# A change to a kernel

A Trainium2 kernel in raw Bass. Each change is traced through the code before it is run; then its result is given, and at the end why.

## The inputs

From the reference program:

~~~python
kernel_name = 'mk_flamingo_gated_d1_seqx_r2_16b317'
~~~

The reference program's inputs, by name, type and shape:

~~~text
x: float32 [16, 256, 1024]
ctx_1024: float32 [16, 256, 512]
mask_Bx1x2048_ff1: float32 [16, 1, 1024]
mask_Bx1x1024_ff1: float32 [16, 1, 512]
g_xattn: float32 [1]
g_ffn: float32 [1]
L0_xattn_wq: float32 [256, 256]
L0_xattn_bq: float32 [256]
L0_xattn_wk: float32 [256, 256]
L0_xattn_bk: float32 [256]
L0_xattn_wv: float32 [256, 256]
L0_xattn_bv: float32 [256]
L0_xattn_wo: float32 [256, 256]
L0_xattn_bo: float32 [256]
L0_xattn_gamma: float32 [256]
L0_xattn_beta: float32 [256]
L0_ffn_w1: float32 [1024, 1024]
L0_ffn_w3: float32 [1024, 1024]
L0_ffn_w2: float32 [1024, 1024]
L0_ffn_wr: float32 [8, 1024]
~~~

## The kernel

This version passes the check below. Parts that the changes do not touch are left out, as marked.

~~~python
from contextlib import ExitStack
import concourse.bass as bass
from concourse import mybir
ALU = mybir.AluOpType
ACT = mybir.ActivationFunctionType
AX = mybir.AxisListType
F32 = mybir.dt.float32
F16 = mybir.dt.float16
I32 = mybir.dt.int32
U32 = mybir.dt.uint32
RMAX = bass.bass_isa.ReduceOp.max
P = 128
NB = 16
S = 256
T = 1024
TC = 512
HD = 32
NE = 8
CH = S // P
TT = T // P
CT = TC // P
PAIRS = NB // 2
TOK = 2 * S
FT = T // P
KT = TOK // P
GROUPS = FT + 2 * KT
# ... lines 27 to 38 left out
def build(nc, a, out):
# ... lines 40 to 44 left out
    def need(eng, s, count):
        if isinstance(count, int) and count <= 0:
            return
        eng.wait_ge(s, count)
    def first_pair(j):
        return isinstance(j, int) and j == 0
    with ctx:
# ... lines 52 to 59 left out
        h1_hi = sb("h1_hi", [P, FT, TOK], F16)
        h1_lo = sb("h1_lo", [P, FT, TOK], F16)
# ... lines 62 to 67 left out
        ya = sb("ya", [P, CH, TC])
        y_hi = [x_hi[:, b, 0, :].rearrange("p (c t) -> p c t", c=CH) for b in range(2)]
        y_lo = [x_hi[:, b, 1, :].rearrange("p (c t) -> p c t", c=CH) for b in range(2)]
        ub = sb("ub", [P, 2, 2048])
        qk = [ub[:, b, :].rearrange("p (t n) -> p t n", t=CT) for b in range(2)]
# ... lines 73 to 75 left out
        act_t = sb("act_t", [P, 2, TOK])
        h2_hi = sb("h2_hi", [P, 2, TOK], F16)
        h2_lo = sb("h2_lo", [P, 2, TOK], F16)
# ... lines 79 to 83 left out
        bo_b = sb("bo_b", [P, S])
# ... lines 85 to 93 left out
        mtab = sb("mtab", [P, PAIRS, 56])
        mcur = sb("mcur", [P, 56])
        m1c = mcur[:, 0:16].rearrange("p (b t) -> p b t", b=2)
        m2c = mcur[:, 16:32].rearrange("p (b t) -> p b t", b=2)
        m2s = mcur[:, 32:48].rearrange("p (b t) -> p b t", b=2)
        mcc = mcur[:, 48:56].rearrange("p (b t) -> p b t", b=2)
        minus = sb("minus", [P, 8])
# ... lines 101 to 106 left out
        co = sb("co", [P, 4, 2])
# ... lines 108 to 115 left out
        ysc = sb("ysc", [P, 2, 4])
# ... lines 117 to 123 left out
        pspare = sb("pspare", [P, 1])
# ... lines 125 to 139 left out
        names = """y_in mrow_in w1a_in w1b_in w3a_in w3b_in small_in
# ... lines 141 to 143 left out
            mcur_set ln1_stat ln1_mv ln1_var ln1_rstd ln1_coef xs_ready xhi_ready xlo_ready mtmp_step xpre_ready
            y_max y_all y_clamp y_bits y_scale y_hi_set y_split
            qk_mm qk_evac q_ready sc_mm sm_copy sm_max sm_sub sm_exp sm_sum sm_rec s_ready
            t1_mm t1_evac mt_mm mt_hi mt_lo cb_mm cb_evac
            ub_part ub_ready e_mm e_xt u_ready u_stat cn_mv cn_var cn_rstd cn_mask cn_coef v_ready
# ... lines 149 to 153 left out
        sm = {n: sem(n) for n in names}
# ... lines 155 to 159 left out
        msk = act_t[:, 0, 0:P]
        mskc = act_t[0:NB * CT, 0, P:2 * P]
        vrow = act_t[0:6, 0, 2 * P:3 * P]
        vcol = act_t[:, 1, 0:6]
        graw = act_t[:, 1, 8:10]
        smalls = [(wn[:, 2 * n:2 * n + 2, :], a[w].rearrange("(c p) n -> p c n", p=P))
                  for n, w in enumerate(("wq", "wk", "wv", "wo"))]
        smalls += [(wrs, a["wr"]), (msk, a["mask"].rearrange("q o (t p) -> (q o t) p", p=P)),
                   (mskc, a["mask_cond"].rearrange("q o (t p) -> (q o t) p", p=P)),
                   (qkb_b[:, 0:S], a["bq"].partition_broadcast(P)), (qkb_b[:, S:2 * S], a["bk"].partition_broadcast(P)),
                   (bo_b[:, :], a["bo"].partition_broadcast(P)),
# ... lines 171 to 178 left out
        def _(sp):
            def load_x(j):
                for b in range(2):
                    need(sp, out_done[b], 16 * j)
                    need(sp, sm["xs2_ready"], 2 * j + b - 1)
                    sp.dma_start(xa[b], xd[2 * j + b]).then_inc(x_in[b], 16)
            def load_y(q):
                need(sp, sm["y_split"], q)
                sp.dma_start(ya[:, :, :], yd[q]).then_inc(sm["y_in"], 16)
            def load_mask(q):
                need(sp, sm["xpre_ready"], q)
                sp.dma_start(mrow[:, :], a["mask"][q, 0, :].partition_broadcast(P)).then_inc(sm["mrow_in"], 16)
            def store(j):
                for b in range(2):
                    q = 2 * j + b
                    need(sp, sm["x2_ready"], 4 * q + 4)
# ... lines 195 to 227 left out
        def _(pool):
            pool.memset(ident[:, :], 0.0)
            pool.memset(nhalf[:, :], -0.5)
            pool.memset(minus[:, :], -1.0)
# ... lines 232 to 240 left out
            def coefs(q, mvt, cot, n, eps, scale, what, used, mask=None):
                s_mv, s_var, s_rstd, s_coef = (sm[what + x] for x in ("_mv", "_var", "_rstd", "_coef"))
                pool.wait_ge(s_mv, q + 1)
                if used is not None:
                    need(pool, *used)
                pool.tensor_tensor(cot[:, 1, 0:n], mvt[:, 0:n, 0], minus[:, 0:n], ALU.mult)
                pool.tensor_scalar(cot[:, 0, 0:n], mvt[:, 0:n, 1], eps, scale ** -2, ALU.add, ALU.mult)\
                    .then_inc(s_var, 1)
                pool.wait_ge(s_var, q + 1)
                if mask is None:
                    pool.tensor_tensor(cot[:, 2, 0:n], cot[:, 0, 0:n], nhalf[:, 0:n], ALU.pow).then_inc(s_rstd, 1)
                else:
# ... lines 253 to 255 left out
                    pool.tensor_tensor(cot[:, 2, 0:n], cot[:, 4, 0:n], mask, ALU.mult).then_inc(s_rstd, 1)
                pool.wait_ge(s_rstd, q + 1)
                pool.tensor_tensor(cot[:, 3, 0:n], cot[:, 1, 0:n], cot[:, 2, 0:n], ALU.mult).then_inc(s_coef, 1)
# ... lines 259 to 281 stand in the diff
                            pool.wait_ge(sm["mrow_in"], 16 * (q + 1))
                            pool.wait_ge(sm["gcol_set"], 1)
                            need(pool, sm["xpre_ready"], q)
                        else:
                            pool.wait_ge(sm["mtmp_step"], 7 * q + 2 * n)
                        pool.tensor_tensor(mtmp[:, :], mrow[:, h], gcol[:, 1, c:c + 1].broadcast_to([P, TC]), ALU.mult)\
                            .then_inc(sm["mtmp_step"], 1)
# ... lines 289 to 296 stand in the diff
                    coefs(q, mv2, co2, CH, EPS, XS, "ln2", (sm["xs2_ready"], q))
            ln1(0)
            ln1(1)
            coefs(0, mvc, coc, 8, EPS, 1.0, "ws", None)
# ... lines 301 to 307 stand in the diff
                for s in range(STAGES):
                    attention(i + 1, s)
        @block.tensor
        def _(pe):
            def prepare():
# ... lines 313 to 315 left out
                pe.transpose(fbk[0][:, P:P + NB * CT], mskc, ident[0:NB * CT, 0:NB * CT])
# ... lines 317 to 328 left out
            def weight(i):
# ... lines 330 to 336 left out
                need(pe, sm["w_lo"], i - 3 if i < 16 else i - 1)
# ... lines 338 to 341 left out
            def project(q, b, t):
                if t == 0:
                    pe.wait_ge(sm["y_split"], q + 1)
                if b == 0:
                    need(pe, sm["xt_lo_set"], 4 * q - 3 + t)
                elif t == 2:
                    pe.wait_ge(sm["sm_copy"], q)
                n = 0
                for c in range(CH):
                    for left, right in ((y_hi, wqk_hi), (y_hi, wqk_lo), (y_lo, wqk_hi)):
                        mm = pe.matmul(att[t][:, :], left[b][:, c, P * t:P * t + P], right[:, c, :],
                                       start=n == 0, stop=n == 5)
                        n += 1
                mm.then_inc(sm["qk_mm"], 1)
            def scores(q, b):
                pe.wait_ge(sm["q_ready"], CT * (q + 1))
                for g in range(CH):
                    for t in range(CT):
                        mm = pe.matmul(att[2][:, P * g:P * g + P], qk[b][:, t, P * g:P * g + P],
                                       qk[b][:, t, S + P * g:S + P * g + P], start=t == 0, stop=t == CT - 1)
                mm.then_inc(sm["sc_mm"], 1)
            def out_times_scores(q, b):
                pe.wait_ge(sm["s_ready"], q + 1)
                if b == 1:
                    pe.wait_ge(sm["cb_evac"], q)
                for g in range(CH):
                    mm = pe.matmul(att[3][:, S * g:S * g + S], sblk[:, b, g, :], wo_t[:, g, :], start=True, stop=True)
                mm.then_inc(sm["t1_mm"], 1)
            def times_value(q, b):
                pe.wait_ge(sm["t1_evac"], q + 1)
                need(pe, *((sm["sm_copy"], q + 2) if b == 0 else (sm["mt_lo"], q)))
                for c in range(CH):
                    for g in range(CH):
                        mm = pe.matmul(att[2][:, S * c:S * c + S], wv_n[:, g, P * c:P * c + P], t1[:, g, :],
                                       start=g == 0, stop=g == CH - 1)
                mm.then_inc(sm["mt_mm"], 1)
                for g in range(CH):
                    mm = pe.matmul(att[3][:, 0:S], bv_b[:, g, :], t1[:, g, :], start=g == 0, stop=g == CH - 1)
                mm.then_inc(sm["cb_mm"], 1)
            def long_product(q, b, t):
# ... lines 382 to 384 left out
                if t >= 4 or b == 1:
                    need(pe, sm["u_ready"], TT * q + t - 3)
                elif t >= 2:
# ... lines 388 to 398 left out
            def attention_back(q, b, n):
                pe.wait_ge(sm["v_ready"], TT * q + 4 * (n % 2) + 4)
                if b == 1:
                    need(pe, sm["x2_ready"], 4 * q + n - 3)
                else:
                    need(pe, sm["u_ready"], TT * (q + 1) + 5 + n)
# ... lines 405 to 408 left out
            def tokens_transposed(q, b, n):
                if n == 0:
                    pe.wait_ge(sm["xs2_ready"], q + 1)
                if b == 1:
                    need(pe, sm["xt_lo_set"], 4 * q + n - 3)
                else:
                    need(pe, sm["x2_ready"], 4 * (q + 1) + n + 1)
                for r in range(4):
                    t, c = 2 * n + r // 2, r % 2
                    mm = pe.transpose(att[n][:, P * r:P * r + P], xs[b][:, c, P * t:P * t + P], ident[:, :])
# ... lines 419 to 435 stand in the diff
                elif s in (12, 14) and d % 2 == 0:
                    b = (s - 12) // 2
                    tokens_transposed(2 * j + b, b, d // 2)
            def ffn(j, g, d):
                if g == GROUPS:
                    j, g = j + 1, 0
                bk = fbk[g % 2]
                if d == 0 and g == 0:
                    need(pe, sm["z_used"], GROUPS * j - 1)
                if d == 0 and g > 1:
                    need(pe, sm["z_used"], GROUPS * j + g - 1)
# ... lines 447 to 452 left out
                else:
                    if g == FT:
                        pe.wait_ge(sm["h_lo"], GROUPS * j + d + 1)
                    k, f = (g - FT) // 2, slice(TOK * (g % 2), TOK * (g % 2) + TOK)
                    tok = slice(P * k, P * k + P)
                    parts = ((h1_hi[:, d, tok], w3_hi[:, d, f]), (h1_hi[:, d, tok], w3_lo[:, d, f]),
                             (h1_lo[:, d, tok], w3_hi[:, d, f]))
# ... lines 460 to 470 left out
            def gated_sum(j, g):
                pe.wait_ge(sm["h_lo"], GROUPS * j + g + 1)
# ... lines 473 to 476 left out
                for m in range(4):
                    blk = 4 * (g % 2) + m
                    for n, h in enumerate((h2_hi, h2_lo)):
                        mm = pe.matmul(abk[:, 16 * blk:16 * blk + 16], h[:, g % 2, P * m:P * m + P], gts[:, k, :],
                                       start=g == FT and m == 0 and n == 0, stop=g == GROUPS - 1 and m == 3 and n == 1,
                                       skip_group_check=True)
                mm.then_inc(sm["acc_mm"], 1)
            def value_out(n):
# ... lines 485 to 487 left out
                need(pe, sm["w2_copy"], n - 3)
# ... lines 489 to 491 left out
            def group(j, g, ja=None, w3=False):
                for d in range(FT):
                    if w3 and g in W3_TR and d % 4 == 0:
                        for i in (0, 1):
                            weight(16 + 4 * (g - W3_TR[0]) + d // 2 + i)
                    if ja is not None:
                        attention(ja, g - 1, d)
                    ffn(j, g, d)
                if g == ROUTER:
                    if w3:
                        pe.wait_ge(sm["w_lo"], 32)
                    router(j)
                if FT < g <= GROUPS:
                    gated_sum(j, g - 1)
# ... lines 506 to 513 left out
            for s in range(STAGES):
# ... lines 515 to 517 left out
                for d in range(FT):
                    attention(0, s, d)
            pe.wait_ge(sm["w_lo"], 16)
            group(0, 0)
            for g in range(1, GROUPS + 1):
                group(0, g, 1, w3=True)
            with pe.Fori(0, PAIRS - 2) as i:
                for g in range(1, GROUPS + 1):
                    group(i + 1, g, i + 2)
            for g in range(1, GROUPS):
                group(PAIRS - 1, g)
# ... lines 529 to 534 left out
            gated_sum(PAIRS - 1, GROUPS - 1)
# ... lines 536 to 538 left out
        def _(act):
            def normed(q, b, c_, s_coef, s_done):
                act.wait_ge(s_coef, q + 1)
                for c in range(CH):
                    ins = act.activation(xs[b][:, c, :], xa[b][:, c, :], ACT.Identity,
                                         bias=c_[:, 3, c:c + 1], scale=c_[:, 2, c:c + 1])
                ins.then_inc(s_done, 1)
            for dst, src in smalls[:8]:
                act.dma_start(dst, src).then_inc(sm["small_in"], 16)
            for b in range(2):
                normed(b, b, co, sm["ln1_coef"], sm["xs_ready"])
# ... lines 550 to 552 left out
            for n in range(8):
                dst = wv_n[:, n - 4, :] if n in (4, 5) else ws[:, n, :]
                act.activation(dst, wn[:, n, :], ACT.Identity, bias=coc[:, 3, n:n + 1], scale=coc[:, 2, n:n + 1])\
                    .then_inc(sm["ws_norm"], 1)
            for n in range(3):
                act.wait_ge(sm["ws_tr"], n + 1)
                if n < 2:
                    act.activation(wqk_hi[:, n, :], att[n][:, :], ACT.Copy, scale=WS).then_inc(sm["ws_copy"], 1)
                else:
                    act.activation(wo_t[:, :, :], att[n][:, :].rearrange("p (c n) -> p c n", c=CH), ACT.Copy)\
# ... lines 563 to 565 left out
            act.activation(wr_t[:, :, 0:NE], fbk[1][:, 0:FT * NE].rearrange("p (d n) -> p d n", d=FT), ACT.Copy,
                           scale=sc[:, 2, 2:3]).then_inc(sm["wr_hi"], 1)
            def weight(i):
                dst, n, k = (w1_hi, w3_hi)[i // 16], i % 16, i // 16
                if n == 0:
                    act.wait_ge(sm["w_scale"], 2 + k)
                act.wait_ge(sm["w_tr"], 2 * (i // 2) + 2)
# ... lines 573 to 614 stand in the diff
                                       scale=coc[:, 2, t:t + 1]).then_inc(sm["v_ready"], 1)
                if s in (12, 14):
                    b, q = (s - 12) // 2, 2 * j + (s - 12) // 2
                    for n in range(4):
                        act.wait_ge(sm["g_mm"], 4 * q + n + 1)
                        act.activation(xt_hi[:, 2 * n:2 * n + 2, S * b:S * b + S],
                                       att[n][:, :].rearrange("p (t n) -> p t n", t=2), ACT.Copy)\
                            .then_inc(sm["xt_hi_set"], 1)
# ... lines 623 to 636 stand in the diff
                act.activation(gd[:, 1, :], gd[:, 0, :], ACT.Exp, scale=fs[:, 2:3]).then_inc(sm["rt_exp"], 1)
            def group(j, g, ja=None, w3=False):
                split = w3 and g in W3_TR
                if split:
# ... lines 641 to 668 stand in the diff
                        act.wait_ge(sm["w2_tr"], n + 1)
                        at = slice(512 * (n % 2), 512 * (n % 2) + 512)
                        act.activation(w2t[:, n // 2, at], att[n % 4][:, :], ACT.Copy).then_inc(sm["w2_copy"], 1)
        @block.vector
        def _(dve):
            def carry():
                dve.memset(spare[:, :], 0.0)
            def y_largest(q, b):
                dve.wait_ge(sm["y_in"], 16 * (q + 1))
                dve.tensor_reduce(ysc[:, b, 0:1], ya[:, :, :], AX.XY, ALU.max, apply_absolute_value=True)\
                    .then_inc(sm["y_max"], 1)
            def y_scale(q, b):
                dve.wait_ge(sm["y_all"], q + 1)
                dve.tensor_scalar(ysc[:, b, 0:1], ysc[:, b, 1:2], 1e-30, None, ALU.max).then_inc(sm["y_clamp"], 1)
                dve.wait_ge(sm["y_clamp"], q + 1)
                si = ysc[:, b, :].bitcast(I32)
                dve.tensor_scalar(si[:, 0:1], si[:, 0:1], 0x7F800000, None, ALU.bitwise_and).then_inc(sm["y_bits"], 1)
                dve.wait_ge(sm["y_bits"], q + 1)
                dve.tensor_scalar(si[:, 2:3], si[:, 0:1], -1.0, float(268 << 23), ALU.mult, ALU.add)
                dve.tensor_scalar(si[:, 3:4], si[:, 0:1], -float(24 << 23), None, ALU.add).then_inc(sm["y_scale"], 1)
            def y_low(q, b):
                dve.wait_ge(sm["y_hi_set"], q + 1)
                dve.scalar_tensor_tensor(out=y_lo[b], in0=ya[:, :, :], scalar=ysc[:, b, 2:3], in1=y_hi[b],
                                         op0=ALU.mult, op1=ALU.subtract).then_inc(sm["y_split"], 1)
            def scale_of(n, k, src, parts):
# ... lines 694 to 702 left out
                dve.tensor_scalar(si[:, 2:3], si[:, 0:1], -1.0, float(268 << 23), ALU.mult, ALU.add)
# ... lines 704 to 706 left out
            def prepare():
                dve.wait_ge(sm["small_in"], SMALL)
                for n in range(8):
                    ins = dve.bn_stats(bst2[:, n, :], wn[:, n, :])
                ins.then_inc(sm["ws_stat"], 1)
                dve.wait_ge(sm["ws_stat"], 1)
                for n in range(8):
                    ins = dve.bn_aggr(mvc[:, n, :], bst2[:, n, :])
                ins.then_inc(sm["ws_mv"], 1)
                dve.wait_ge(sm["mask_tr"], 1)
                dve.tensor_copy(vcol, fbk[0][:, 2 * P:2 * P + 6])
                dve.tensor_copy(mtab[:, :, 0:16], fbk[0][:, 0:P].rearrange("p (j n) -> p j n", j=PAIRS))
                dve.tensor_copy(mtab[:, :, 48:56], fbk[0][:, P:P + 64].rearrange("p (j n) -> p j n", j=PAIRS))\
                    .then_inc(sm["mask_copy"], 1)
                dve.wait_ge(sm["mask_copy"], 1)
                dve.tensor_tensor(mtab[:, :, 16:32], mtab[:, :, 0:16], mtab[:, :, 0:16], ALU.mult)
                dve.tensor_tensor(mtab[:, :, 48:56], mtab[:, :, 48:56], mtab[:, :, 48:56], ALU.mult)\
                    .then_inc(sm["mask_sq"], 1)
                dve.wait_ge(sm["mask_sq"], 1)
                dve.tensor_scalar(mtab[:, :, 32:48], mtab[:, :, 16:32], 1.0 / MS, None, ALU.mult)\
# ... lines 727 to 729 left out
                dve.tensor_scalar(gcol[:, :, :], vcol[:, 2:6].rearrange("p (a c) -> p a c", a=2), tg[:, 0:1], None, ALU.mult).then_inc(sm["gcol_set"], 1)
                dve.tensor_scalar(bo_b[:, :], bo_b[:, :], XS, None, ALU.mult)
                dve.wait_ge(sm["s_zero"], 1)
                for g in range(CH):
                    ins = dve.tensor_scalar(bv_b[:, g, :], bv_b[:, g, :], vcol[:, g:g + 1], None, ALU.mult)
                ins.then_inc(sm["bias_set"], 1)
# ... lines 736 to 738 left out
                y_largest(0, 0)
                for n in range(2):
                    dve.wait_ge(sm["ws_copy"], n + 1)
                    dve.scalar_tensor_tensor(out=wqk_lo[:, n, :], in0=att[n][:, :], scalar=WS, in1=wqk_hi[:, n, :],
                                             op0=ALU.mult, op1=ALU.subtract).then_inc(sm["ws_lo"], 1)
                y_scale(0, 0)
                dve.wait_ge(sm["wr_hi"], 1)
                dve.scalar_tensor_tensor(out=wr_t[:, :, NE:2 * NE],
                                         in0=fbk[1][:, 0:FT * NE].rearrange("p (d n) -> p d n", d=FT), scalar=sc[:, 2, 2:3], in1=wr_t[:, :, 0:NE], op0=ALU.mult, op1=ALU.subtract)\
                    .then_inc(sm["wr_lo"], 1)
            def largest_part(k, i):
                half = slice(4 * i, 4 * i + 4)
                dve.wait_ge(sm[f"w{1 + 2 * k}{'ab'[i]}_in"], 64)
                dve.tensor_reduce(wmx[:, k, half], (w1n, w3n)[k][:, half], AX.XY, ALU.max, apply_absolute_value=True)\
                    .then_inc(sm["w_part"], 1)
                if i == 1:
                    dve.wait_ge(sm["w_part"], 2 * k + 2)
                    scale_of(1 + k, k, wmx[:, k, :], P)
                    scales(k)
            def weight(i):
                (hi, lo), n, k = ((w1_hi, w1_lo), (w3_hi, w3_lo))[i // 16], i % 16, i // 16
# ... lines 760 to 762 left out
                dve.scalar_tensor_tensor(out=lo[:, n // 2, at], in0=bk[:, :], scalar=sc[:, k, 2:3],
                                         in1=hi[:, n // 2, at], op0=ALU.mult, op1=ALU.subtract)\
                    .then_inc(sm["w_lo"], 1)
            def scales(k):
                if k == 0:
                    dve.tensor_scalar(fs[:, 0:1], sc[:, 0, 3:4], 2.0 ** -11, None, ALU.mult)
                    dve.tensor_scalar(fs[:, 2:3], sc[:, 2, 3:4], 1.0 / XS, None, ALU.mult).then_inc(sm["fs_set"], 1)
                else:
                    dve.tensor_scalar(fs[:, 1:2], sc[:, 0, 3:4], sc[:, 1, 3:4], 2.0 ** 9, ALU.mult, ALU.mult)\
                        .then_inc(sm["fs_part"], 1)
                    dve.wait_ge(sm["fs_part"], 1)
                    dve.tensor_scalar(fs[:, 3:4], fs[:, 1:2], tg[:, 1:2], 2.0 ** 26, ALU.mult, ALU.mult)\
                        .then_inc(sm["fs_set"], 1)
            def ln1(j, b):
                q = 2 * j + b
                dve.wait_ge(x_in[b], 16 * (j + 1))
                need(dve, sm[("ln2_mv", "ln1_mv")[b]], q)
                for n in range(4):
                    ins = dve.bn_stats(bst[:, n, :], xa[b][:, n // 2, TC * (n % 2):TC * (n % 2) + TC])
                ins.then_inc(sm["ln1_stat"], 1)
                dve.wait_ge(sm["ln1_stat"], q + 1)
                need(dve, sm["ln1_coef"], q)
                carry()
                for c in range(CH):
                    ins = dve.bn_aggr(mv[:, c, :], bst[:, 2 * c:2 * c + 2, :])
                ins.then_inc(sm["ln1_mv"], 1)
            def x_high(q, b):
                dve.wait_ge(sm["xs_ready"], q + 1)
                dve.tensor_copy(x_hi[:, b], xs[b]).then_inc(sm["xhi_ready"], 1)
            def softmax(q, b):
                dve.wait_ge(sm["sc_mm"], q + 1)
                for h in range(4):
                    r = slice(HD * h, HD * h + HD)
                    ins = dve.tensor_copy(dg[r, :, :], att[2][r, 0:2 * P].rearrange("p (g n) -> p g n", g=CH)[:, :, r])
                ins.then_inc(sm["sm_copy"], 1)
                dve.wait_ge(sm["sm_copy"], q + 1)
                dve.tensor_reduce(dr[:, 0, :], dg[:, :, :], AX.X, ALU.max).then_inc(sm["sm_max"], 1)
                dve.wait_ge(sm["sm_max"], q + 1)
                dve.tensor_tensor(dg[:, :, :], dg[:, :, :], dr[:, 0, :].unsqueeze(2).broadcast_to([P, CH, HD]),
                                  ALU.subtract).then_inc(sm["sm_sub"], 1)
                dve.wait_ge(sm["sm_exp"], q + 1)
                dve.tensor_reduce(dr[:, 1, :], dg[:, :, :], AX.X, ALU.add).then_inc(sm["sm_sum"], 1)
                dve.wait_ge(sm["sm_sum"], q + 1)
                dve.reciprocal(dr[:, 2, :], dr[:, 1, :]).then_inc(sm["sm_rec"], 1)
                dve.wait_ge(sm["sm_rec"], q + 1)
                for h in range(4):
                    r = slice(HD * h, HD * h + HD)
                    ins = dve.tensor_tensor(sblk[r, b, :, r], dg[r, :, :],
                                            dr[r, 2, :].unsqueeze(2).broadcast_to([HD, CH, HD]), ALU.mult)
                ins.then_inc(sm["s_ready"], 1)
            def bias_tiles(q, b):
                dve.wait_ge(sm["ub_part"], q + 1)
                dve.wait_ge(sm["cb_evac"], q + 1)
                for t in range(TT):
                    ins = dve.scalar_tensor_tensor(out=u[b][:, t, :], in0=cb[:, b, :], scalar=m2c[:, b, t:t + 1],
                                                   in1=u[b][:, t, :], op0=ALU.mult, op1=ALU.add)
                ins.then_inc(sm["ub_ready"], 1)
            def attention_out(q, b):
                dve.wait_ge(sm["ub_ready"], q + 1)
                def stats(t):
                    dve.wait_ge(sm["u_ready"], TT * q + t + 1)
                    dve.bn_stats(bst2[:, t, :], u[b][:, t, :]).then_inc(sm["u_stat"], 1)
                for t in range(TT):
                    bk = att[t % 4]
                    dve.wait_ge(sm["e_mm"], TT * q + t + 1)
                    dve.tensor_tensor(u[b][:, t, :], u[b][:, t, :], bk[:, 0:S], ALU.add).then_inc(sm["e_xt"], 1)
                    if t > 0:
                        stats(t - 1)
                    dve.wait_ge(sm["e_xt"], TT * q + t + 1)
                    dve.scalar_tensor_tensor(out=u[b][:, t, :], in0=bk[:, S:2 * S], scalar=m2s[:, b, t:t + 1],
                                             in1=u[b][:, t, :], op0=ALU.mult, op1=ALU.add).then_inc(sm["u_ready"], 1)
                stats(TT - 1)
                dve.wait_ge(sm["u_stat"], TT * (q + 1))
                need(dve, sm["cn_coef"], q)
                carry()
                for t in range(TT):
                    ins = dve.bn_aggr(mvc[:, t, :], bst2[:, t, :])
                ins.then_inc(sm["cn_mv"], 1)
            def residual(q, b):
# ... lines 842 to 847 left out
                for n in range(4):
                    c, h = n // 2, slice(TC * (n % 2), TC * (n % 2) + TC)
                    dve.wait_ge(sm["f_mm"], 4 * q + n + 1)
                    dve.scalar_tensor_tensor(out=xa[b][:, c, h], in0=att[n][:, :], scalar=gcol[:, 0, c:c + 1],
                                             in1=xa[b][:, c, h], op0=ALU.mult, op1=ALU.add).then_inc(sm["x2_ready"], 1)
# ... lines 853 to 855 left out
                dve.wait_ge(sm["ln2_stat"], 4 * (q + 1))
                need(dve, sm["ln2_coef"], q)
                carry()
# ... lines 859 to 903 stand in the diff
                    b, q = (s - 12) // 2, 2 * j + (s - 12) // 2
                    for n in range(4):
                        dve.wait_ge(sm["xt_hi_set"], 4 * q + n + 1)
                        dve.tensor_tensor(xt_lo[:, 2 * n:2 * n + 2, S * b:S * b + S],
                                          att[n][:, :].rearrange("p (t n) -> p t n", t=2),
# ... lines 909 to 921 stand in the diff
                dve.wait_ge(sm["rt_mm"], j + 1)
                dve.tensor_copy(lg[:, :, :], rbk[:, 0:KT * 16].rearrange("p (k n) -> p k n", k=KT))\
                    .then_inc(sm["rt_copy"], 1)
# ... lines 925 to 928 left out
                for k in range(KT):
                    ins = dve.max(top[:, k, :], lgs[:, k, :])
                ins.then_inc(sm["rt_max"], 1)
                dve.wait_ge(sm["rt_max"], j + 1)
                dve.tensor_tensor(gd[:, 0, :], top[:, :, 1], top[:, :, 0], ALU.subtract).then_inc(sm["rt_gap"], 1)
                for k in range(KT):
                    ins = dve.max_index(topi[:, k, :], top[:, k, :], lgs[:, k, :])
                ins.then_inc(sm["rt_idx"], 1)
                dve.wait_ge(sm["rt_idx"], j + 1)
                dve.tensor_copy(topf[:, :, :], topi[:, :, 0:2]).then_inc(sm["rt_idx2"], 1)
            def gates(j):
# ... lines 940 to 944 left out
                for n, e in enumerate((e1t, e2t)):
                    ins = dve.tensor_tensor(e[:, :, :], iot[:, :].unsqueeze(1).broadcast_to([P, KT, NE]),
                                            topf[:, :, n].unsqueeze(2).broadcast_to([P, KT, NE]), ALU.is_equal)
                ins.then_inc(sm["rt_eq"], 1)
                dve.wait_ge(sm["rt_g1"], j + 1)
                dve.tensor_tensor(gd[:, 3, :], gd[:, 1, :], gd[:, 2, :], ALU.mult).then_inc(sm["rt_g2"], 1)
                dve.wait_ge(sm["rt_eq"], j + 1)
                dve.wait_ge(sm["rt_g2"], j + 1)
                for n, e in enumerate((e1t, e2t)):
                    ins = dve.tensor_tensor(e[:, :, :], e[:, :, :], gd[:, 2 + n, :].unsqueeze(2).broadcast_to([P, KT, NE]),
                                            ALU.mult)
                ins.then_inc(sm["rt_sel"], 1)
# ... lines 957 to 963 left out
            def group(j, g, ja=None, w3=False):
                split = w3 and g in W3_TR
                if g == ROUTER + 1:
                    gates(j)
                if split:
# ... lines 969 to 979 stand in the diff
                dve.wait_ge(sm["acc_mm"], 8 * (j + 1))
                dve.wait_ge(sm["acc_ready"], j + 1)
                dve.tensor_tensor(acc[:, :, :], acc[:, :, :], abk[:, 0:P].rearrange("p (k n) -> p k n", k=FT),
                                  ALU.add).then_inc(sm["acc_ready"], 1)
# ... lines 984 to 990 left out
                dve.wait_ge(sm["acc_ready"], PAIRS + 1 + h)
                dve.tensor_tensor(acs[:, blocks, :], acc[:, blocks, 0:NE], acc[:, blocks, NE:2 * NE], ALU.add)\
                    .then_inc(sm["acs_set"], 1)
# ... lines 994 to 1017 stand in the diff
            last_sums(1)
            dve.wait_ge(sm["row_in"], 16)
            dve.wait_ge(sm["fs_set"], 2)
            for h in range(2):
                dve.wait_ge(sm["fin_mm"], h + 1)
                at = slice(512 * h, 512 * h + 512)
                dve.scalar_tensor_tensor(out=out8[:, at], in0=att[h][0:NE, :], scalar=fs[0:NE, 3:4], in1=wrs[:, at],
                                         op0=ALU.mult, op1=ALU.add).then_inc(sm["fin_ready"], 1)
# ... lines 1026 to 1046 left out
~~~

## The check

Each version is built for the chip and then run in the instruction-level simulator with its race detector on. The run must end, and the outputs must be finite and agree with the reference within bounds. A version can fail by a data race, a semaphore race, a deadlock, NaN or inf, wrong values, a read of memory that it has not written, or a refusal by the build. The simulator fills memory that was never written with NaN and refuses most reads of bytes that still belong to an earlier tile.

## Change 1, to the kernel above

~~~diff
--- before.py
+++ after.py
@@ -259,23 +259,24 @@
             def largest(n, k):
                 pool.wait_ge(sm["w_max"], n + 1)
                 pool.partition_all_reduce(sc[:, k, 1:2], sc[:, k, 0:1], P, RMAX).then_inc(sm["w_all"], 1)
+            def y_largest(q, b):
+                pool.wait_ge(sm["y_max"], q + 1)
+                pool.tensor_tensor(pspare[:, :], minus[:, 0:1], minus[:, 0:1], ALU.mult)
+                pool.partition_all_reduce(ysc[:, b, 1:2], ysc[:, b, 0:1], P, RMAX).then_inc(sm["y_all"], 1)
             def ln1(q):
                 coefs(q, mv, co, CH, EPS, XS, "ln1", (sm["xs_ready"], q))
             def attention(j, s):
-                if s in (0, 1):
-                    b, q = s, 2 * j + s
-                    if s == 1 and not first_pair(j):
-                        ln1(q)
-                    pool.wait_ge(sm["y_max"], q + 1)
-                    pool.tensor_tensor(pspare[:, :], minus[:, 0:1], minus[:, 0:1], ALU.mult)
-                    pool.partition_all_reduce(ysc[:, b, 1:2], ysc[:, b, 0:1], P, RMAX).then_inc(sm["y_all"], 1)
-                    if s == 0 and not first_pair(j):
-                        ln1(q)
-                b, q = (s + 1) % 2, 2 * j + (s + 1) % 2
-                if s in (3, 4):
+                b, q = s % 2, 2 * j + s % 2
+                if s == 0:
+                    y_largest(q, b)
+                if s in (0, 1) and not first_pair(j):
+                    ln1(q)
+                if s == 1:
+                    y_largest(q, b)
+                if s in (2, 3):
                     pool.wait_ge(sm["xhi_ready"], q + 1)
                     pool.tensor_tensor(x_lo[:, b], xs[b], x_hi[:, b], ALU.subtract).then_inc(sm["xlo_ready"], 1)
-                if s in (5, 6):
+                if s in (4, 5):
                     for n in range(4):
                         c, h = n // 2, slice(TC * (n % 2), TC * (n % 2) + TC)
                         if n == 0:
@@ -289,8 +290,8 @@
                         pool.wait_ge(sm["mtmp_step"], 7 * q + 2 * n + 1)
                         pool.tensor_tensor(xa[b][:, c, h], xa[b][:, c, h], mtmp[:, :], ALU.add)\
                             .then_inc(sm["mtmp_step" if n < 3 else "xpre_ready"], 1)
-                if s in (8, 9):
-                    b, q = s - 8, 2 * j + s - 8
+                if s in (7, 8):
+                    b, q = s - 7, 2 * j + s - 7
                     coefs(q, mvc, coc, TT, EPS * XS * XS, 1.0, "cn", (sm["v_ready"], TT * q), m1c[:, b, :])
                 if s in (10, 11):
                     q = 2 * j + s - 10
@@ -301,7 +302,7 @@
             largest(0, 2)
             for s in range(STAGES):
                 attention(0, s)
-                if s == 0:
+                if s == 1:
                     largest(1, 0)
             largest(2, 1)
             with pool.Fori(0, PAIRS - 1) as i:
@@ -419,17 +420,16 @@
                 mm.then_inc(sm["g_mm"], 1)
             def attention(j, s, d):
                 b = s % 2
-                if s == 1 and d >= 4:
-                    project(2 * j, 0, d - 4)
-                elif s == 3 and d % 2 == 0:
-                    project(2 * j + 1, 1, d // 2)
-                elif (s, d) in ((2, 3), (4, 0)):
-                    scores(2 * j + s // 2 - 1, s // 2 - 1)
-                elif s in (4, 5) and d == 4:
-                    out_times_scores(2 * j + s - 4, s - 4)
-                elif (s, d) in ((5, 0), (6, 2)):
-                    times_value(2 * j + s - 5, s - 5)
-                elif s in (8, 9):
+                if s in (0, 2) and d % 2 == 0:
+                    project(2 * j + s // 2, s // 2, d // 2)
+                elif s in (1, 3) and d == 0:
+                    scores(2 * j + s // 2, s // 2)
+                elif s in (3, 4) and d == 4:
+                    out_times_scores(2 * j + s - 3, s - 3)
+                elif (s, d) in ((4, 0), (5, 2)):
+                    times_value(2 * j + s - 4, s - 4)
+                elif s in (7, 8):
+                    b = s - 7
                     long_product(2 * j + b, b, d)
                 elif s in (10, 11) and d % 2 == 0:
                     attention_back(2 * j + b, b, d // 2)
@@ -573,42 +573,42 @@
                 bk = wbk[i % 4] if i < 16 else wbk[2 + i % 2]
                 act.activation(dst[:, n // 2, 512 * (n % 2):512 * (n % 2) + 512], bk[:, :], ACT.Copy,
                                scale=sc[:, k, 2:3]).then_inc(sm["w_hi"], 1)
+            def y_high(q, b):
+                act.wait_ge(sm["y_scale"], q + 1)
+                act.activation(y_hi[b], ya[:, :, :], ACT.Copy, scale=ysc[:, b, 2:3]).then_inc(sm["y_hi_set"], 1)
             def attention(j, s):
-                b, q = s % 2, 2 * j + s % 2
+                if s == 1:
+                    y_high(2 * j + 1, 1)
                 if s in (0, 2):
-                    b, q = s // 2, 2 * j + s // 2
-                    act.wait_ge(sm["y_scale"], q + 1)
-                    act.activation(y_hi[b], ya[:, :, :], ACT.Copy, scale=ysc[:, b, 2:3]).then_inc(sm["y_hi_set"], 1)
-                if s in (0, 1) and not first_pair(j):
-                    normed(2 * j + s, s, co, sm["ln1_coef"], sm["xs_ready"])
-                if s in (1, 3):
                     b, q = s // 2, 2 * j + s // 2
                     for t in range(CT):
                         act.wait_ge(sm["qk_evac"], CT * q + t + 1)
                         act.activation(qk[b][:, t, 0:S], qk[b][:, t, 0:S], ACT.Copy, scale=mcc[:, b, t:t + 1])\
                             .then_inc(sm["q_ready"], 1)
-                if s in (2, 4):
-                    q = 2 * j + s // 2 - 1
+                if s == 0 and not first_pair(j):
+                    normed(2 * j + 1, 1, co, sm["ln1_coef"], sm["xs_ready"])
+                if s in (1, 3):
+                    q = 2 * j + s // 2
                     act.wait_ge(sm["sm_sub"], q + 1)
                     act.activation(dg[:, :, :], dg[:, :, :], ACT.Exp, scale=SCORE).then_inc(sm["sm_exp"], 1)
-                if s in (6, 7):
+                if s in (5, 6):
                     for t in range(TT):
-                        ins = act.activation(u[s - 6][:, t, :], bo_b[:, :], ACT.Copy, scale=m1c[:, s - 6, t:t + 1])
+                        ins = act.activation(u[s - 5][:, t, :], bo_b[:, :], ACT.Copy, scale=m1c[:, s - 5, t:t + 1])
                     ins.then_inc(sm["ub_part"], 1)
-                if s in (5, 6):
-                    b, q = s - 5, 2 * j + s - 5
+                if s in (4, 5):
+                    b, q = s - 4, 2 * j + s - 4
                     act.wait_ge(sm["mt_mm"], q + 1)
                     act.activation(m_hi[:, b], att[2][:, :].rearrange("p (c n) -> p c n", c=CH), ACT.Copy, scale=MS)\
                         .then_inc(sm["mt_hi"], 1)
                     act.wait_ge(sm["cb_mm"], q + 1)
                     act.activation(cb[:, b, :], att[3][:, 0:S], ACT.Copy, scale=XS).then_inc(sm["cb_evac"], 1)
-                if s in (4, 5):
-                    q = 2 * j + s - 4
+                if s in (3, 4):
+                    q = 2 * j + s - 3
                     act.wait_ge(sm["t1_mm"], q + 1)
                     act.activation(t1[:, :, :], att[3][:, :].rearrange("p (c n) -> p c n", c=CH), ACT.Copy)\
                         .then_inc(sm["t1_evac"], 1)
-                if s in (9, 10):
-                    b, q = s - 9, 2 * j + s - 9
+                if s in (8, 9):
+                    b, q = s - 8, 2 * j + s - 8
                     act.wait_ge(sm["cn_coef"], q + 1)
                     for t in range(TT):
                         act.activation(u[b][:, t, :], u[b][:, t, :], ACT.Identity, bias=coc[:, 3, t:t + 1],
@@ -623,14 +623,14 @@
                 if s in (11, 12):
                     normed(2 * j + s - 11, s - 11, co2, sm["ln2_coef"], sm["xs2_ready"])
             def ffn(j, g):
-                first = g % GROUPS < FT
+                first = g < FT
                 act.wait_ge(sm["z_mm"], GROUPS * j + g + 1)
                 act.activation(act_t[:, g % 2, :], fbk[g % 2][:, :], ACT.Tanh,
                                scale=fs[:, 0:1] if first else fs[:, 1:2]).then_inc(sm["th_ready"], 1)
-                if FT + 2 <= g < GROUPS:
+                if g >= FT + 2:
                     act.wait_ge(sm["acc_mm"], 8 * j + g - FT - 1)
                 act.wait_ge(sm["z_used"], GROUPS * j + g + 1)
-                act.activation(h1_hi[:, g % GROUPS, :] if first else h2_hi[:, g % 2, :], act_t[:, g % 2, :], ACT.Copy,
+                act.activation(h1_hi[:, g, :] if first else h2_hi[:, g % 2, :], act_t[:, g % 2, :], ACT.Copy,
                                scale=H1S if first else H2S).then_inc(sm["h_hi"], 1)
             def gates(j):
                 act.wait_ge(sm["rt_gap"], j + 1)
@@ -641,28 +641,33 @@
                     for i in (0, 1):
                         weight(16 + 4 * (g - W3_TR[0]) + i)
                 if ja is not None:
-                    attention(ja, g - 1)
+                    if g == 0:
+                        y_high(2 * ja, 0)
+                    else:
+                        attention(ja, g - 1)
                 if split:
                     for i in (2, 3):
                         weight(16 + 4 * (g - W3_TR[0]) + i)
                 if w3 and g == FT:
                     act.wait_ge(sm["fs_set"], 2)
                 ffn(j, g)
+                if ja is not None and g == 0:
+                    normed(2 * ja, 0, co, sm["ln1_coef"], sm["xs_ready"])
                 if g == ROUTER:
                     gates(j)
+            y_high(0, 0)
             for s in range(STAGES):
                 if s in W1_TR:
                     for i in range(4):
                         weight(4 * (s - W1_TR[0]) + i)
                 attention(0, s)
             act.wait_ge(sm["fs_set"], 1)
-            group(0, 0)
-            for g in range(1, GROUPS + 1):
+            for g in range(GROUPS):
                 group(0, g, 1, w3=True)
             with act.Fori(0, PAIRS - 2) as i:
-                for g in range(1, GROUPS + 1):
+                for g in range(GROUPS):
                     group(i + 1, g, i + 2)
-            for g in range(1, GROUPS):
+            for g in range(GROUPS):
                 group(PAIRS - 1, g)
                 if g >= FT:
                     for n in (2 * (g - FT), 2 * (g - FT) + 1):
@@ -859,45 +864,38 @@
                 for c in range(CH):
                     ins = dve.bn_aggr(mv2[:, c, :], bst[:, 2 * c:2 * c + 2, :])
                 ins.then_inc(sm["ln2_mv"], 1)
+            def masks(j):
+                need(dve, sm["cn_coef"], 2 * j)
+                need(dve, sm["q_ready"], 2 * CT * j)
+                dve.tensor_copy(mcur[:, :], mtab[:, j, :]).then_inc(sm["mcur_set"], 1)
+                dve.wait_ge(sm["mcur_set"], j + 1)
             def attention(j, s):
-                if s == 0:
-                    need(dve, sm["cn_coef"], 2 * j)
-                    need(dve, sm["q_ready"], 2 * CT * j)
-                    dve.tensor_copy(mcur[:, :], mtab[:, j, :]).then_inc(sm["mcur_set"], 1)
-                    dve.wait_ge(sm["mcur_set"], j + 1)
-                if s == 0:
-                    if not first_pair(j):
-                        y_largest(2 * j, 0)
-                        y_scale(2 * j, 0)
-                        ln1(j, 0)
-                    y_low(2 * j, 0)
-                if s == 1 and not first_pair(j):
-                    ln1(j, 1)
-                if s in (1, 3):
+                if s in (0, 2):
                     b, q = s // 2, 2 * j + s // 2
                     for t in range(CT):
                         dve.wait_ge(sm["qk_mm"], CT * q + t + 1)
                         dve.scalar_tensor_tensor(out=qk[b][:, t, :], in0=att[t][:, :], scalar=ysc[:, b, 3:4],
                                                  in1=qkb_b[:, :], op0=ALU.mult, op1=ALU.add).then_inc(sm["qk_evac"], 1)
+                if s == 0:
+                    if not first_pair(j):
+                        ln1(j, 1)
+                    y_largest(2 * j + 1, 1)
+                    y_scale(2 * j + 1, 1)
+                if s in (1, 3):
+                    softmax(2 * j + s // 2, s // 2)
                 if s == 1:
-                    y_largest(2 * j + 1, 1)
-                if s == 2:
-                    y_scale(2 * j + 1, 1)
-                if s in (2, 4):
-                    softmax(2 * j + s // 2 - 1, s // 2 - 1)
-                if s == 2:
                     y_low(2 * j + 1, 1)
-                if s in (2, 3):
-                    x_high(2 * j + s - 2, s - 2)
-                if s in (6, 7):
-                    bias_tiles(2 * j + s - 6, s - 6)
+                if s in (1, 2):
+                    x_high(2 * j + s - 1, s - 1)
                 if s in (5, 6):
-                    b, q = s - 5, 2 * j + s - 5
+                    bias_tiles(2 * j + s - 5, s - 5)
+                if s in (4, 5):
+                    b, q = s - 4, 2 * j + s - 4
                     dve.wait_ge(sm["mt_hi"], q + 1)
                     dve.scalar_tensor_tensor(out=m_lo[:, b], in0=att[2][:, :].rearrange("p (c n) -> p c n", c=CH), scalar=MS,
                                              in1=m_hi[:, b], op0=ALU.mult, op1=ALU.subtract).then_inc(sm["mt_lo"], 1)
-                if s in (8, 9):
-                    attention_out(2 * j + s - 8, s - 8)
+                if s in (7, 8):
+                    attention_out(2 * j + s - 7, s - 7)
                 if s in (10, 11):
                     residual(2 * j + s - 10, s - 10)
                 if s in (12, 14):
@@ -909,13 +907,13 @@
                                           xt_hi[:, 2 * n:2 * n + 2, S * b:S * b + S], ALU.subtract)\
                             .then_inc(sm["xt_lo_set"], 1)
             def ffn(j, g):
-                buf, first = act_t[:, g % 2, :], g % GROUPS < FT
+                buf, first = act_t[:, g % 2, :], g < FT
                 dve.wait_ge(sm["th_ready"], GROUPS * j + g + 1)
                 dve.scalar_tensor_tensor(out=buf, in0=buf, scalar=1.0, in1=fbk[g % 2][:, :], op0=ALU.add, op1=ALU.mult)\
                     .then_inc(sm["z_used"], 1)
                 dve.wait_ge(sm["h_hi"], GROUPS * j + g + 1)
-                hi = h1_hi[:, g % GROUPS, :] if first else h2_hi[:, g % 2, :]
-                lo = h1_lo[:, g % GROUPS, :] if first else h2_lo[:, g % 2, :]
+                hi = h1_hi[:, g, :] if first else h2_hi[:, g % 2, :]
+                lo = h1_lo[:, g, :] if first else h2_lo[:, g % 2, :]
                 dve.scalar_tensor_tensor(out=lo, in0=buf, scalar=H1S if first else H2S, in1=hi,
                                          op0=ALU.mult, op1=ALU.subtract).then_inc(sm["h_lo"], 1)
             def top_two(j):
@@ -969,11 +967,22 @@
                     for i in (0, 1):
                         weight(16 + 4 * (g - W3_TR[0]) + i)
                 if ja is not None:
-                    attention(ja, g - 1)
+                    if g == 0:
+                        y_largest(2 * ja, 0)
+                        y_scale(2 * ja, 0)
+                        y_low(2 * ja, 0)
+                    else:
+                        attention(ja, g - 1)
                 if split:
                     for i in (2, 3):
                         weight(16 + 4 * (g - W3_TR[0]) + i)
                 ffn(j, g)
+                if g == 0:
+                    if not first_pair(j):
+                        add_sums(j - 1)
+                    if ja is not None:
+                        masks(ja)
+                        ln1(ja, 0)
                 if g == ROUTER:
                     top_two(j)
             def add_sums(j):
@@ -994,24 +1003,24 @@
             ln1(0, 0)
             ln1(0, 1)
             prepare()
+            y_low(0, 0)
+            masks(0)
+            largest_part(0, 0)
             for s in range(STAGES):
                 if s in W1_TR:
                     for i in range(4):
                         weight(4 * (s - W1_TR[0]) + i)
                 attention(0, s)
-                if s in (0, 1):
-                    largest_part(0, s)
+                if s == 0:
+                    largest_part(0, 1)
                 if s in (12, 14):
                     largest_part(1, (s - 12) // 2)
-            group(0, 0)
-            for g in range(1, GROUPS + 1):
+            for g in range(GROUPS):
                 group(0, g, 1, w3=True)
-            add_sums(0)
             with dve.Fori(0, PAIRS - 2) as i:
-                for g in range(1, GROUPS + 1):
+                for g in range(GROUPS):
                     group(i + 1, g, i + 2)
-                add_sums(i + 1)
-            for g in range(1, GROUPS - 1):
+            for g in range(GROUPS - 1):
                 group(PAIRS - 1, g)
             last_sums(0)
             ffn(PAIRS - 1, GROUPS - 1)
~~~

### Trace

1. Hunks in diff order:
   - Pool: a `y_largest` helper. Stage tests move: x_lo 3,4 to 2,3; xpre 5,6 to 4,5; cn 8,9 to 7,8. `largest(1, 0)` moves to after stage 1.
   - PE: project 1,3 to 0,2; scores to (1,0),(3,0); out_times_scores to 3,4; times_value to (4,0),(5,2); long_product to 7,8. Banks att[0..3].
   - ACT: `y_high` is split out and the stages move. Groups run 0..15 instead of 1..16, with `y_high(2*ja, 0)` and `normed(2*ja, 0)` around `ffn(j, 0)`.
   - DVE: the same rotation, with `masks`, `ln1(ja, 0)` and `add_sums(j - 1)` after `ffn(j, 0)`; prologue order of `largest_part` changed.

2. Loop coverage. FT=8, KT=4, GROUPS=16, CT=4, TT=8. PE still runs g=1..16, where `g == GROUPS` becomes (j+1, 0). ACT and DVE now run j=0 with ja=1, j=1..6 with ja=2..7, then j=7 without ja. `ffn` is met for 16j+0..15 in order on both, as on PE. Stages 0..14 come at g=1..15; no printed ACT or DVE branch has s=15. `g % GROUPS` is no longer needed because g never reaches 16 there. Sums: `add_sums(j - 1)` is skipped for the integer 0, runs 0..5 in the loop and 6 at j=7, then `last_sums`. The set is unchanged.

3. Prologue. Does `y_scale(1, 1)`, now in DVE stage 0, hang? DVE: `prepare`, `y_low(0, 0)`, `masks(0)`, `largest_part(0, 0)`, evacuation, `y_largest(1, 1)`, then `y_all` >= 2. Pool does `largest(0, 2)`, stage 0 (y_all 1), and stage 1 (y_all 2) with no ln1 for the first pair. Only then `largest(1, 0)`, whose w_max 2 comes from DVE's `largest_part(0, 1)` after stage 0. The orders match, closed by `if s == 1:` beside `largest(1, 0)`. ACT meets `y_high(0, 0)` after its wr_hi work, so DVE's wr_hi wait does not block y_scale in a cycle.

4. Steady state around g=0, ja=2. DVE: y_largest(4), y_scale(4) (y_all 5), y_low(4) (y_hi_set 5), ffn(1,0), add_sums(0), masks(2), ln1(2,0). ACT: y_high(4), ffn(1,0), normed(4). Pool: y_largest(4), then ln1(4). PE has issued ffn(1,0) in its group 16; then it does gated_sum(0,15), which waits h_lo 16, already posted by DVE's group 15. add_sums(0) waits acc_mm 8, posted there. No edge returns to PE's later project. Closes.

5. Stage 0 to 1. PE project(4) waits y_split 5, posted at g=0. DVE evacuates four banks, does ln1(2,1), y_largest(5), y_scale(5). Pool stage 1 does ln1(5) first, wanting ln1_mv 6 and xs_ready 5; the latter is ACT's normed(4) at g=0. Then y_all 6. ACT stage 0: q_ready, normed(5); stage 1: y_high(5), exp. DVE stage 1: softmax(4), y_low(5), x_high(4). ACT's y_high precedes the exp that softmax wants, and its y_scale was posted in stage 0. No cycle.

6. y_hi[b] and y_lo[b] are views of x_hi[:, b]. Could `x_high(4, 0)` overwrite y while project reads it? The evacuation in the preceding DVE stage waited for all four qk_mm, the last of which ends the reads. For b=1, stage 2 puts the evacuation before `x_high`. In the other direction, y_high(4) overwrites x_hi[0] of pair 1; its y_scale wait follows DVE's waits on every e_mm of that pair, and Pool's x_lo read was ordered ahead of those products if the left-out long_product wait covers xlo_ready. That left-out wait is not moved by the diff. Closes.

7. att banks. project(2j,0,t) waits xt_lo_set 4q-3+t, freeing bank t. scores(b=0) into att[2] waits q_ready, after evacuation. project b=1: t=0,1,3 are evacuated before q_ready, already waited for by scores; t=2 waits sm_copy q. scores b=1 at (3,0) waits q_ready for q=2j+1. out_times_scores b=0 at (3,4) uses att[3], already evacuated by that same wait. times_value at (4,0) waits t1_evac and sm_copy q+2. At (4,4) cb_evac q guards att[3]; at (5,2) t1_evac and mt_lo q guard att[3] and att[2]. The Trainium skill's PSUM page asks for semaphores by bank; each handover has one.

8. Does ACT stage 4 order fit? It waits mt_mm (PE 4,0), cb_mm, then t1_mm for b=1 (PE 4,4), which itself needs cb_evac b=0. cb is evacuated first, and t1 is rewritten only after both reading products finished. Stage 5: ub_part b=0 precedes the mt_mm b=1 wait; DVE bias_tiles b=0 needs ub_part and cb_evac b=0, both available. Closes.

9. long_product now sits with g=8: at depth d PE also waits h_lo 16j+d+1, at most 16j+8, posted by DVE in group 7, ahead of attention_out in group 8. Its own u_ready waits are fed by earlier e_mm. Some waits there are left out; banks 0 and 1 were freed in stage 2, and 2 and 3 by mt_lo and cb_evac. The shift leaves stage 6 between the last evacuation and this product, as before. cn: Pool stage 8 waits v_ready 8q for b=1, posted by ACT stage 8, which wants only Pool's stage 7 coefficients. Closes.

10. mcur and xs. `masks(ja)` waits cn_coef 2ja and q_ready 8ja, covering Pool and ACT mcc readers; ACT's m1c reads were covered by ub_part, and DVE's own m2c and m2s reads by its ub_ready and u_ready waits. New readers follow qk_evac, after mcur_set. xs[0] is rewritten by normed(2ja) after ACT's g_mm waits in stage 12, xs[1] after stage 14. xa is altered by Pool at 4,5, after Pool's xhi_ready waits at 2,3, which follow xs_ready. ub is qk's storage: its rewriting at ACT stage 5 follows sm_sub, hence sc_mm.

11. SP order is partly left out. `load_y(2j+1)` needs only y_split 2j+1, posted at g=0 or the prologue, and y(1) was needed early before too. `load_x` needs xs2_ready and stores from stages 10 to 12, before the next g=0. W3 weight interleaving: PE's depth-4 weights need the two DVE posts made at the start of the same group, before attention. No cycle is visible.

12. Every suspicion closed. The riskiest new access is ACT's y_high(2ja, 0) over x_hi[0] at g=0, closed by `act.wait_ge(sm["y_scale"], q + 1)` behind DVE's e_mm waits. The remaining risk is in left-out SP and long_product lines. The forecast is a pass.

Verdict before the run: it passes the check (chance of passing: 87 in 100).

### Result

The version passed the check.

## Why change 1 passed

A near version deadlocked:

~~~text
DeadlockException: Deadlock detected!
simulate(): machine quiescent with 69 timeline(s) still parked — deadlock:
  core 0 I-225: parked on SemWait { wait: SyncWait { sync_type: semaphore, id: 115, ant_name: Some("w_max"), wait_mode: sem_ge_imm, wait_value: Some(2), wait_reg: None }, receive_overhead_ns: 35 }
  core 0 I-3544: parked on SemWait { wait: SyncWait { sync_type: semaphore, id: 158, ant_name: Some("y_scale"), wait_mode: sem_ge_imm, wait_value: Some(2), wait_reg: None }, receive_overhead_ns: 8 }
[cut]
~~~

From that version to this one:

~~~diff
--- before.py
+++ after.py
@@ -303,5 +303,5 @@
             for s in range(STAGES):
                 attention(0, s)
-                if s == 0:
+                if s == 1:
                     largest(1, 0)
             largest(2, 1)
~~~

The most fragile point is the first trip, where Pool and DVE each wait on the other. DVE's stage 0 now ends with `y_largest(2 * j + 1, 1)` and `y_scale(2 * j + 1, 1)`, the latter waiting for `y_all` 2, and only afterwards runs `largest_part(0, 1)`. That call reaches `scale_of(1 + k, k, wmx[:, k, :], P)`, likely the source of `w_max` 2; the incrementing line is left out.

Pool posts `y_all` 2 in its stage 1. `if s == 1:` therefore puts `largest(1, 0)`, with its `w_max` wait, behind that post, so both queues have the same order.

The near version kept `if s == 0:`. Pool parked in `largest(1, 0)` before its second `y_largest`; DVE could not pass `y_scale`, so it never reached `largest_part(0, 1)`. The message shows I-225 parked on `w_max` for 2, matching Pool's wait, and I-3544 parked on `y_scale` for 2, likely ACT's `y_high(2 * j + 1, 1)`. DVE's own `y_all` wait is not in the printed part and is inferred from the code.

The deciding rule comes from the code: one engine's blocked wait holds back its later posts, so the two queues must reach these exchanges in a compatible order.

On a chip. No chip run of this version is shown, and a pass in the simulator leaves that open.

The trace in hindsight. The forecast was right. Step 3 decided it: it lined up Pool's `y_all` 2 with DVE's `largest_part(0, 1)` and closed the cycle on `if s == 1:`, the very line the near version lacked. Step 6 rested on a left-out `long_product` wait for `xlo_ready`, and steps 9 and 11 on other left-out `long_product` and SP lines; the pass settles those doubts for the simulated run.

To carry over. When a change moves a two-engine exchange to an earlier pipeline stage, write out both engines' prologue order of waits and posts, including one-off calls placed between stages, and check that no blocked wait stands before the post its partner needs.
